# A change to a kernel

A Trainium2 kernel in raw Bass. Each change is traced through the code before it is run; then its result is given, and at the end why.

## The inputs

From the reference program:

~~~python
kernel_name = 'mk_hybrid_d1_jaxref_r8_972ff3'
~~~

The reference program's inputs, by name, type and shape:

~~~text
L0_attn_a_query: float32 [4, 512, 128]
L0_attn_a_W_qkv: float32 [384, 128]
L0_attn_a_b_qkv: float32 [384]
L0_attn_a_W_out: float32 [128, 128]
L0_attn_a_b_out: float32 [128]
L0_attn_a_weight_q: float32 [16, 3, 8]
L0_attn_a_weight_v: float32 [16, 3, 8]
L0_attn_b_Wq: float32 [128, 128]
L0_attn_b_bq: float32 [128]
L0_attn_b_Wk: float32 [128, 128]
L0_attn_b_bk: float32 [128]
L0_attn_b_Wv: float32 [128, 128]
L0_attn_b_bv: float32 [128]
L0_attn_b_Wo: float32 [128, 128]
L0_attn_b_bo: float32 [128]
L0_attn_b_Ws: float32 [16, 128]
L0_attn_b_bs: float32 [16]
L0_ffn_Wg: float32 [128, 8]
L0_ffn_W1: float32 [8, 128, 256]
L0_ffn_W2: float32 [8, 256, 128]
~~~

## The kernel

This version passes the check below. Parts that the changes do not touch are left out, as marked.

~~~python
from contextlib import ExitStack
import concourse.bass as bass
from concourse import mybir
F32 = mybir.dt.float32
F16 = mybir.dt.float16
BF16 = mybir.dt.bfloat16
ALU = mybir.AluOpType
ACT = mybir.ActivationFunctionType
AX_X = mybir.AxisListType.X
P = 128
B, L, D = 4, 512, 128
T = L // P
H, DH = 16, 8
GROUPS, HG = 4, 4
E, HID = 8, 256
HALVES = HID // P
N_GLOBAL = 64
K_TOP = L // 4
ROUNDS = K_TOP // 8
SLOT = 32
LN_EPS = 1e-5
SCALE = float(1.0 / (DH ** 0.5))
TAKEN = -3.0e38
OFF = -1.0e30
SHIFT = 24
LOCAL, GLOBAL, TOP = range(3)
BANDS = [(0, 16, 0), (16, 32, 1), (32, 64, 2), (64, 128, None)]
UNITS_Q = HG * (T + 2)
UNITS = HG * T + HG + HG // 2
ROWS = T + 2
PT_RING = 8
NG = B * GROUPS
class Steps:
    def __init__(self, eng, sem):
        self.eng, self.sem, self.n = eng, sem, 0
    def link(self, ins):
        self.n += 1
        ins.then_inc(self.sem, 1)
        self.eng.wait_ge(self.sem, self.n)
def key_range(t):
    return max(t - 1, 0), min(t + 1, T - 1) + 1
def q_units(r):
    return range(UNITS_Q * r // (T + 1), UNITS_Q * (r + 1) // (T + 1)) if r <= T else range(0)
def row_of(unit):
    g, u = divmod(unit, UNITS)
    return g * ROWS + min(u // HG, T + 1)
def shared_bank_uses():
    order = [("qk", 0), ("kv", 0), ("qk", 1), ("kv", 1), ("again", 0)]
    for g in range(NG):
        for r in range(ROWS):
            if g and r < 3:
                order.append(("norm", g - 1, r))
            order += [("tail", g // GROUPS - 1, k) for k in tail_at(g, r)]
        order += [("qk", g + 2)] * (g + 2 < NG) + [("again", g + 1)] * (g + 1 < NG) + [("kv", g + 2)] * (g + 2 < NG)
    order += [("norm", NG - 1, n) for n in range(3)] + [("tail", B - 1, k) for k in range(4)]
    uses = {}
    for u in order:
        uses[u] = len(uses)
    return uses
def tail_at(g, r):
    if g < GROUPS or r < T or g % GROUPS > 1:
        return ()
    return (2 * (g % GROUPS) + r - T,)
def build(nc, x, w_qv, w_out, haar, haar_inv, chan, rows, w_gate, w1, w2, w_qkv, w_s, w_o,
          ident, band_q, band_k, tri, iota, tie, kshift, out):
    ctx = ExitStack()
    with ctx:
        def sb(name, shape, dt=F32):
            return ctx.enter_context(nc.sbuf_tensor(name, shape, dt))
        def sem(name):
            return ctx.enter_context(nc.semaphore(name))
        WQV = sb("WQV", [P, 2 * D])
        WOUT = sb("WOUT", [P, D])
        HAAR = sb("HAAR", [P, P])
        HINV = sb("HINV", [P, P])
        CHAN = sb("CHAN", [P, 10])
        ROW = sb("ROW", [P, 5 * D])
        WG = sb("WG", [P, E])
        W1 = sb("W1", [P, E, HID])
        W2 = sb("W2", [P, E, HALVES, D])
        WQKV = sb("WQKV", [P, 3 * D])
        WS = sb("WS", [P, SLOT])
        WO = sb("WO", [P, D])
        IDENT = sb("IDENT", [P, P])
        BANDQ = sb("BANDQ", [P, 3 * P])
        BANDK = sb("BANDK", [P, 2, P], BF16)
# ... lines 87 to 89 left out
        IDB = sb("IDB", [P, P], BF16)
        IDH = sb("IDH", [P, P], F16)
        TRI = sb("TRI", [P, 2, P], BF16)
        IOTA = sb("IOTA", [P, P], BF16)
        TIE = sb("TIE", [P, E, E])
        KSH = sb("KSH", [P, 3])
        WPROD = sb("WPROD", [P, 3])
        BQV = sb("BQV", [P, 2])
        HALF = sb("HALF", [P, T])
        X = sb("X", [P, B * T, D])
        XNT_ALL = sb("XNT_ALL", [P, B * L])
        COMB = sb("COMB", [P, B * T, E])
        QKV = sb("QKV", [P, B * T, 3 * D])
        VG = sb("VG", [P, B, D])
        POS = sb("POS", [P, T, P])
        STAT = {n: sb(f"STAT_{n}", [P, T, 6]) for n in "agct"}
        MV = {n: sb(f"MV_{n}", [P, T, 2]) for n in "agct"}
        VE = {n: sb(f"VE_{n}", [P, T]) for n in "agct"}
        RSTD = {n: sb(f"RSTD_{n}", [P, T]) for n in "agct"}
        XN = {n: sb(f"XN_{n}", [P, T, D]) for n in "agct"}
        XB = [sb(f"XB{n}", [P, T, D]) for n in range(2)]
        HXT = sb("HXT", [P, L])
        QS = sb("QS", [P, L])
        VS = sb("VS", [P, L])
        PR = sb("PR", [P, L])
        CS = sb("CS", [P, L])
        GM = sb("GM", [P, T])
        GL = sb("GL", [P, T, E])
        GE = sb("GE", [P, T, E])
        GP = sb("GP", [P, T, E])
        GT = sb("GT", [P, T, E, E])
        GQ = sb("GQ", [P, T, E, E])
        GR = sb("GR", [P, T, E])
        RELU = [sb(f"RELU{n}", [P, L]) for n in range(4)]
        HID_T = [sb(f"HID{n}", [P, HALVES, L]) for n in range(2)]
        SC = sb("SC", [P, L])
        SW = sb("SW", [P, L])
        M8 = sb("M8", [P, 8])
        SEL = sb("SEL", [P, T, P], BF16)
        QST = [sb(f"QST{n}", [P, T, H, SLOT], F16) for n in range(2)]
        KST = [sb(f"KST{n}", [P, T, H, SLOT], F16) for n in range(2)]
        V32 = [sb(f"V32{n}", [P, T, H, SLOT]) for n in range(2)]
        VR = sb("VR", [P, T, H, DH])
        V3 = [sb(f"V3{n}", [P, T, H, 3, DH], BF16) for n in range(2)]
        VG2 = [sb(f"VG2{n}", [P, H // 2, SLOT]) for n in range(2)]
        OH = [sb(f"OH{n}", [P, HG, T, P], BF16) for n in range(2)]
        QT1 = [sb(f"QT1{n}", [P, L], F16) for n in range(2)]
        QT2 = sb("QT2", [P, L], F16)
        KT = [sb(f"KT{n}", [P, L], F16) for n in range(2)]
        KG = [sb(f"KG{n}", [P, N_GLOBAL], F16) for n in range(2)]
        KS = [sb(f"KS{n}", [P, K_TOP], F16) for n in range(2)]
        VSEL = [sb(f"VSEL{n}", [P, HG, SLOT]) for n in range(2)]
        MX = [sb(f"MX{n}", [P, T, HG]) for n in range(2)]
        JUNK = [sb(f"JUNK{n}", [P, 3 * P]) for n in range(2)]
        PT = [sb(f"PT{n}", [P, L]) for n in range(PT_RING)]
        OS = [sb(f"OS{n}", [P, L]) for n in range(3)]
        RD = sb("RD", [P, 3, T, HG])
        NRM = [sb(f"NRM{n}", [P, T, HG, DH]) for n in range(3)]
        AT = sb("AT", [P, T, D])
        ATT = CS
        BANK = [ctx.enter_context(nc.psum_tensor(f"BANK{n}", [P, 512], F32)) for n in range(8)]
        UP_BANK, DOWN_BANK = BANK[0:2], BANK[2:4]
        A_BANK, C_BANK = BANK[4:7], BANK[7]
        OUT_BANK = BANK[0:3]
        P2_BANK = BANK[3:5]
        P1_BANK = BANK[5:7]
        MISC = BANK[7]
        MISC16 = MISC[:, :].bitcast(F16)
        names = """first_in rest_in bias_ready consts_ready zeros_ready
            a_mv a_rstd a_xn a_haar a_haar_s a_qv a_qv_s a_prod a_coef a_coef_s a_back a_xb a_x1
            g_mv g_rstd g_xn g_t g_t_s g_logit g_sub g_exp g_comb
            c_mv c_rstd c_xn c_t c_t_s c_qkv c_stored
            sel_score sel_score_s sel_mask sel_t sel_t_s sel_pos sel_done
            stack stack_v onehot onehot_dve p1_done max_done max_all
            misc_full misc_free p2_done exp_done pv_done out_s att_done
            t_xb t_mv t_rstd t_xn t_exp t_comb stored dve_step pool_step""".split()
        S = {n: sem(n) for n in names}
        F = [{n: sem(f"ffn{f}_{n}") for n in ("up", "relu", "square", "square_act", "down", "acc")}
             for f in range(2)]
        USES = shared_bank_uses()
        def full(*use):
            return USES[use] + 1
        def free(*use):
            return USES[use]
        def seq(b):
            return slice(b * T, (b + 1) * T)
        def cols(b, t=None):
            return slice(b * L, (b + 1) * L) if t is None else slice(b * L + t * P, b * L + (t + 1) * P)
        def c_bank(c, t):
            return C_BANK if c < B - 1 else BANK[t]
        def heads(x):
            return x.rearrange("p t (h d) -> p t h d", h=H)
        block = ctx.enter_context(nc.Block())
        @block.sync
        def _(sp):
            for b in range(B):
                sp.dma_start(X[:, seq(b), :], x[:, seq(b), :]).then_inc(S["first_in"], 16)
                if b == 0:
                    for dst, src in ((HAAR[:, :], haar), (WQV[:, :], w_qv),
                                     (CHAN[:, :], chan), (ROW[:, :], rows), (WOUT[:, :], w_out),
                                     (HINV[:, :], haar_inv), (IDENT[:, :], ident), (WG[:, :], w_gate),
                                     (TIE[:, :, :], tie)):
                        sp.dma_start(dst, src).then_inc(S["first_in"], 16)
            for dst, src in ((W1[:, :, :], w1), (W2[:, :, :, :], w2), (WQKV[:, :], w_qkv),
                             (BANDK32[:, :], band_k), (TRI32[:, :], tri), (IOTA32[:, :], iota),
                             (WS[:, :], w_s), (WO[:, :], w_o), (BANDQ[:, :], band_q),
                             (KSH[:, :], kshift)):
                sp.dma_start(dst, src).then_inc(S["rest_in"], 16)
            for b in range(B):
                sp.wait_ge(F[1]["acc"], b * E + E)
                sp.dma_start(out[:, seq(b), :], X[:, seq(b), :]).then_inc(S["stored"], 16)
            sp.wait_ge(S["stored"], 16 * B)
        @block.gpsimd
        def _(pool):
            steps = Steps(pool, S["pool_step"])
            link = steps.link
            def rstd(n, b):
                pool.wait_ge(S[n + "_mv"], b + 1)
                link(nc.gpsimd.tensor_scalar(VE[n][:, :], MV[n][:, :, 1], LN_EPS, None, ALU.add))
                nc.gpsimd.tensor_tensor(RSTD[n][:, :], VE[n][:, :], HALF[:, :], ALU.pow).then_inc(S[n + "_rstd"], 1)
            def with_bias(b, row):
                bias = ROW[:, row * D:(row + 1) * D].unsqueeze(1).to_broadcast([P, T, D])
                return nc.gpsimd.tensor_tensor(XB[b % 2][:, :, :], X[:, seq(b), :], bias, ALU.add)
            def stacks(b):
                qst, kst = QST[b % 2], KST[b % 2]
                q, k = heads(QKV[:, seq(b), 0:D]), heads(QKV[:, seq(b), D:2 * D])
                nc.gpsimd.tensor_copy(qst[:, :, :, 0:DH], q)
                nc.gpsimd.tensor_copy(kst[:, :, :, 0:DH], k)
                nc.gpsimd.tensor_copy(qst[:, :, :, DH:2 * DH], q)
                link(nc.gpsimd.tensor_copy(kst[:, :, :, 2 * DH:3 * DH], k))
                nc.gpsimd.tensor_tensor(qst[:, :, :, 2 * DH:3 * DH], q, qst[:, :, :, 0:DH], ALU.subtract)
                nc.gpsimd.tensor_tensor(kst[:, :, :, DH:2 * DH], k, kst[:, :, :, 0:DH], ALU.subtract).then_inc(S["stack"], 1)
            def values(b):
                if b >= 2:
                    pool.wait_ge(S["pv_done"], (b - 1) * GROUPS * ROWS)
                with_bias(b, 4).then_inc(S["t_xb"], 1)
                v32, v3, vg2 = V32[b % 2], V3[b % 2], VG2[b % 2]
                v = heads(QKV[:, seq(b), 2 * D:3 * D])
                nc.gpsimd.tensor_copy(v32[:, :, :, 0:DH], v)
                link(nc.gpsimd.tensor_copy(v3[:, :, :, 0, :], v))
                link(nc.gpsimd.tensor_tensor(VR[:, :, :, :], v, v3[:, :, :, 0, :], ALU.subtract))
                link(nc.gpsimd.tensor_copy(v3[:, :, :, 1, :], VR[:, :, :, :]))
                nc.gpsimd.tensor_tensor(v3[:, :, :, 2, :], VR[:, :, :, :], v3[:, :, :, 1, :], ALU.subtract)
                even = QKV[0:64, b * T, 2 * D:3 * D].rearrange("p (m two d) -> p m two d", two=2, d=DH)[:, :, 0, :]
                odd = VG[64:128, b, :].rearrange("p (m two d) -> p m two d", two=2, d=DH)[:, :, 1, :]
                link(nc.gpsimd.tensor_copy(vg2[0:64, :, 0:DH], even))
                nc.gpsimd.tensor_copy(vg2[64:128, :, DH + 1:2 * DH + 1], odd).then_inc(S["stack_v"], 1)
                pool.wait_ge(S["stack_v"], b + 1)
            def onehot(g):
                if g >= 2:
                    pool.wait_ge(S["misc_full"], full("kv", g - 2))
                for i in range(HG):
                    c = g // GROUPS * SLOT + g % GROUPS * HG + i
                    for t in range(T):
                        last = nc.gpsimd.tensor_scalar(OH[g % 2][:, i, t, :], IOTA[:, :], POS[:, t, c:c + 1], None, ALU.is_equal)
                last.then_inc(S["onehot"], 1)
            def attended(g):
                pool.wait_ge(S["misc_free"], free("norm", g, 2) + 1)
                link(nc.gpsimd.tensor_tensor(NRM[0][:, :, :, :], NRM[0][:, :, :, :], NRM[1][:, :, :, :], ALU.add))
                c = g % GROUPS * HG * DH
                o = AT[:, :, c:c + HG * DH].rearrange("p t (i d) -> p t i d", i=HG)
                nc.gpsimd.tensor_tensor(o, NRM[0][:, :, :, :], NRM[2][:, :, :, :], ALU.add).then_inc(S["att_done"], 1)
            link(nc.gpsimd.memset(HALF[:, :], -0.5))
            rstd("a", 0)
            pool.wait_ge(S["first_in"], 16 * 13)
            with_bias(0, 0).then_inc(S["a_xb"], 1)
            rstd("g", 0)
# ... lines 257 to 260 left out
            for v32, vsel, vg2 in zip(V32, VSEL, VG2):
# ... lines 262 to 264 left out
                link(nc.gpsimd.memset(vg2[64:128, :, 2 * DH + 1:2 * DH + 2], 1.0))
            pool.wait_ge(S["rest_in"], 160)
            nc.gpsimd.tensor_copy(BANDK[:, :, :], BANDK32[:, :].rearrange("p (s i) -> p s i", s=2))
            nc.gpsimd.tensor_copy(TRI[:, :, :], TRI32[:, :].rearrange("p (s i) -> p s i", s=2))
            nc.gpsimd.tensor_copy(IOTA[:, :], IOTA32[:, :])
            nc.gpsimd.tensor_copy(IDB[:, :], IDENT[:, :])
            nc.gpsimd.tensor_copy(IDH[:, :], IDENT[:, :]).then_inc(S["consts_ready"], 1)
            pool.wait_ge(S["consts_ready"], 1)
            for b in range(B):
                if b + 1 < B:
                    with_bias(b + 1, 0).then_inc(S["a_xb"], 1)
                if b:
                    rstd("c", b - 1)
                if b + 1 < B:
                    rstd("g", b + 1)
                if b + 2 < B:
                    rstd("a", b + 2)
            rstd("c", B - 1)
            pool.wait_ge(S["c_stored"], B * (T + 1))
            stacks(0)
            values(0)
            pool.wait_ge(S["sel_done"], 1)
            onehot(1)
            onehot(2)
            for g in range(NG):
                b = g // GROUPS
                if g % GROUPS == 1 and b:
                    rstd("t", b - 1)
                if g + 3 < NG:
                    onehot(g + 3)
                if g:
                    attended(g - 1)
                if g % GROUPS == 1 and b + 1 < B:
                    values(b + 1)
            attended(NG - 1)
            rstd("t", B - 1)
        @block.scalar
        def _(act):
            def a_step(s, a):
                if s == 0:
                    act.wait_ge(S["a_haar"], a + 1)
                    nc.scalar.copy(HXT[:, :], A_BANK[0][:, :]).then_inc(S["a_haar_s"], 1)
                elif s == 1:
                    for n, dst in enumerate((QS, VS)):
                        act.wait_ge(S["a_qv"], 2 * a + n + 1)
                        src = A_BANK[1 + n][:, :].rearrange("p (t c) -> p t c", t=T)
                        dv = dst[:, :].rearrange("p (t c) -> p t c", t=T)
# ... lines 312 to 314 left out
                elif s == 2:
                    act.wait_ge(S["a_coef"], a + 1)
                    nc.scalar.copy(CS[:, :], A_BANK[0][:, :]).then_inc(S["a_coef_s"], 1)
                elif s == 5:
                    act.wait_ge(S["g_t"], a + 1)
                    nc.scalar.copy(XNT_ALL[:, cols(a)], A_BANK[2][:, :]).then_inc(S["g_t_s"], 1)
                elif s == 6:
                    act.wait_ge(S["g_sub"], a + 1)
                    nc.scalar.activation(GE[:, :, :], GL[:, :, :], ACT.Exp).then_inc(S["g_exp"], 1)
            def c_step(s, c):
                if s == 2:
                    act.wait_ge(S["c_t"], c + 1)
                    nc.scalar.copy(XNT_ALL[:, cols(c)], C_BANK[:, :]).then_inc(S["c_t_s"], 1)
            def tail(b, k):
                if k == 0:
                    act.wait_ge(S["misc_full"], full("tail", b, 0))
                    nc.scalar.activation(ATT[:, :], MISC[:, :], ACT.Copy, scale=1.0 / 3.0).then_inc(S["misc_free"], 1)
                elif k == 2:
                    act.wait_ge(S["misc_full"], full("tail", b, 2))
                    nc.scalar.copy(XNT_ALL[:, cols(b)], MISC[:, :]).then_inc(S["misc_free"], 1)
            def t_exp(b):
                act.wait_ge(S["misc_free"], free("tail", b, 3) + 1)
                nc.scalar.activation(GE[:, :, :], GL[:, :, :], ACT.Exp).then_inc(S["t_exp"], 1)
            def ffn(f, b, beside):
                s = F[f]
                def hidden(e):
                    for hh in range(HALVES):
                        u = (b * E + e) * HALVES + hh
                        act.wait_ge(s["up"], u + 1)
                        if e >= 2:
                            act.wait_ge(s["square_act" if hh else "square"], b * E + e - 1)
                        nc.scalar.activation(RELU[u % 4][:, :], UP_BANK[hh][:, :], ACT.Relu).then_inc(s["relu"], 1)
                    if e >= 2:
                        act.wait_ge(s["down"], b * E + e - 1)
                    act.wait_ge(s["relu"], u + 1)
                    nc.scalar.activation(HID_T[e % 2][:, 1, :], RELU[u % 4][:, :], ACT.Square).then_inc(s["square_act"], 1)
                hidden(0)
                for e in range(E):
                    if e + 1 < E:
                        hidden(e + 1)
                    beside(e)
            act.wait_ge(S["bias_ready"], 1)
            for s in range(7):
                a_step(s, 0)
            for b in range(B):
                def beside(e):
                    if b + 1 < B:
                        a_step(e, b + 1)
                    if b:
                        c_step(e, b - 1)
                ffn(0, b, beside)
            c_step(2, B - 1)
            act.wait_ge(S["sel_score"], 1)
            nc.scalar.activation(SC[:, :], BANK[5][:, :], ACT.Identity, bias=CHAN[:, 8:9]).then_inc(S["sel_score_s"], 1)
            def transposed_qk(g):
                act.wait_ge(S["misc_full"], full("qk", g))
                nc.scalar.copy(QT1[g % 2][:, :], MISC16[:, 0:L])
                nc.scalar.activation(KT[g % 2][:, :], MISC16[:, L:2 * L], ACT.Identity, bias=KSH[:, LOCAL:LOCAL + 1])
                nc.scalar.activation(KG[g % 2][:, :], MISC16[:, L:L + N_GLOBAL], ACT.Identity,
                                     bias=KSH[:, GLOBAL:GLOBAL + 1]).then_inc(S["misc_free"], 1)
            def transposed_again(g):
                act.wait_ge(S["misc_full"], full("again", g))
                nc.scalar.copy(QT2[:, :], MISC16[:, 0:L]).then_inc(S["misc_free"], 1)
            def probabilities(g, r):
                for n in range(HG // 2 if r == T + 1 else HG):
                    u = g * UNITS + r * HG + n
                    act.wait_ge(S["p2_done"], u + 1)
                    if u >= PT_RING:
                        act.wait_ge(S["pv_done"], row_of(u - PT_RING) + 1)
                    lo, hi = key_range(r) if r < T else (0, T)
                    w = (hi - lo) * P
                    nc.scalar.activation(PT[u % PT_RING][:, 0:w], P2_BANK[u % 2][:, 0:w], ACT.Exp,
                                         scale=SCALE).then_inc(S["exp_done"], 1)
            def outputs(g, n):
                act.wait_ge(S["pv_done"], g * ROWS + (T, T + 1, T + 2)[n])
                if g:
                    act.wait_ge(S["misc_full"], full("norm", g - 1, n))
                r = 64 if n == 2 else P
                nc.scalar.copy(OS[n][0:r, :], OUT_BANK[n][0:r, :]).then_inc(S["out_s"], 1)
# ... lines 394 to 413 left out
                def beside(e):
                    if b == 0 and e in (1, 4):
                        tail(B - 1, 0 if e == 1 else 2)
                    if b == 0 and e == 5:
                        t_exp(B - 1)
                ffn(1, b, beside)
        @block.vector
        def _(dve):
            steps = Steps(dve, S["dve_step"])
            link = steps.link
            def stats(n, b):
                for t in range(T):
                    last = nc.vector.bn_stats(STAT[n][:, t, :], X[:, b * T + t, :])
                link(last)
                for t in range(T):
                    last = nc.vector.bn_aggr(MV[n][:, t, :], STAT[n][:, t, :])
                last.then_inc(S[n + "_mv"], 1)
            def normalize(n, b):
                dve.wait_ge(S[n + "_rstd"], b + 1)
                for t in range(T):
                    last = nc.vector.tensor_scalar(XN[n][:, t, :], X[:, b * T + t, :], MV[n][:, t, 0:1],
                                                   RSTD[n][:, t:t + 1], ALU.subtract, ALU.mult)
                last.then_inc(S[n + "_xn"], 1)
            def gate_differences(logits, done):
                link(nc.vector.reduce_max(GM[:, :], logits, AX_X))
                nc.vector.tensor_tensor(GL[:, :, :], logits, GM[:, :].unsqueeze(2).to_broadcast([P, T, E]),
                                        ALU.subtract).then_inc(done, 1)
            def gate(n, b):
                dve.wait_ge(S[n + "_exp"], b + 1)
# ... lines 443 to 459 left out
            def a_step(s, a):
# ... lines 461 to 470 left out
                elif s == 3:
                    dve.wait_ge(S["a_back"], a + 1)
                    dve.wait_ge(S["a_xb"], a + 1)
                    nc.vector.tensor_tensor(X[:, seq(a), :], A_BANK[1][:, :].rearrange("p (t d) -> p t d", t=T),
                                            XB[a % 2][:, :, :], ALU.add).then_inc(S["a_x1"], 1)
                    dve.wait_ge(S["a_x1"], a + 1)
                    stats("g", a)
# ... lines 478 to 484 left out
            def c_step(s, c):
                if s == 0:
                    dve.wait_ge(F[0]["acc"], (c + 1) * E)
                    stats("c", c)
                elif s == 1:
                    normalize("c", c)
                elif 3 <= s < 3 + T:
                    t = s - 3
                    dve.wait_ge(S["c_qkv"], c * (T + 1) + (t + 1))
                    nc.vector.tensor_tensor(QKV[:, c * T + t, :], c_bank(c, t)[:, 0:3 * D], ROW[:, D:4 * D],
                                            ALU.add).then_inc(S["c_stored"], 1)
                elif s == 3 + T:
                    dve.wait_ge(S["c_qkv"], (c + 1) * (T + 1))
                    nc.vector.tensor_tensor(VG[64:128, c, :], c_bank(c, T)[64:128, 0:D], ROW[64:128, 3 * D:4 * D],
                                            ALU.add).then_inc(S["c_stored"], 1)
            def tail(b, k):
                if k == 1:
                    dve.wait_ge(S["misc_full"], full("tail", b, 1))
                    dve.wait_ge(S["t_xb"], b + 1)
                    nc.vector.tensor_tensor(X[:, seq(b), :], MISC[:, :].rearrange("p (t d) -> p t d", t=T), XB[b % 2][:, :, :],
                                            ALU.add).then_inc(S["misc_free"], 1)
                    dve.wait_ge(S["misc_free"], free("tail", b, 1) + 1)
                    stats("t", b)
                elif k == 2:
# ... lines 509 to 514 left out
            def ffn(f, b, beside):
                s = F[f]
                def square(e):
                    dve.wait_ge(s["relu"], (b * E + e) * HALVES + 1)
                    if e >= 2:
                        dve.wait_ge(s["down"], b * E + (e - 1))
                    r = RELU[(b * E + e) * HALVES % 4]
                    nc.vector.tensor_tensor(HID_T[e % 2][:, 0, :], r[:, :], r[:, :], ALU.mult).then_inc(s["square"], 1)
                square(0)
                for e in range(E):
                    if e + 1 < E:
                        square(e + 1)
                    dve.wait_ge(s["down"], b * E + (e + 1))
                    dve.wait_ge(s["acc"], b * E + e)
                    for t in range(T):
                        xt = X[:, b * T + t, :]
                        last = nc.vector.scalar_tensor_tensor(out=xt, in0=DOWN_BANK[e % 2][:, t * P:(t + 1) * P],
                                                              scalar=COMB[:, b * T + t, e:e + 1], in1=xt,
                                                              op0=ALU.mult, op1=ALU.add)
                    last.then_inc(s["acc"], 1)
                    beside(e)
            dve.wait_ge(S["first_in"], 16 * 13)
            stats("a", 0)
            nc.vector.tensor_tensor(WPROD[:, :], CHAN[:, 0:3], CHAN[:, 3:6], ALU.mult)
            nc.vector.tensor_scalar(BQV[:, :], CHAN[:, 6:8], float(8 ** 0.5), None, ALU.mult).then_inc(S["bias_ready"], 1)
            dve.wait_ge(S["bias_ready"], 1)
            normalize("a", 0)
# ... lines 542 to 545 left out
                def beside(e):
                    if b + 1 < B:
                        a_step(e, b + 1)
                        if e == 7:
                            dve.wait_ge(S["g_comb"], b + 2)
                    if b:
                        c_step(e, b - 1)
                    if b + 2 < B and e == 5:
                        stats("a", b + 2)
                    if b + 2 < B and e == 6:
                        normalize("a", b + 2)
# ... lines 557 to 563 left out
            for n in range(ROUNDS):
# ... lines 565 to 567 left out
                if n == 2:
                    for s in range(3, 4 + T):
                        c_step(s, B - 1)
            nc.vector.tensor_scalar(SC[:, :], SW[:, :], TAKEN, None, ALU.is_equal).then_inc(S["sel_mask"], 1)
            dve.wait_ge(S["sel_t"], 1)
            nc.vector.tensor_copy(SEL[:, :, :], BANK[1][:, :].rearrange("p (t s) -> p t s", t=T)).then_inc(S["sel_t_s"], 1)
# ... lines 574 to 577 left out
            dve.wait_ge(S["consts_ready"], 1)
            for i in range(HG):
                for t in range(T):
                    last = nc.vector.tensor_scalar(OH[0][:, i, t, :], IOTA[:, :], POS[:, t, i:i + 1], None, ALU.is_equal)
            last.then_inc(S["onehot_dve"], 1)
            def stacks(b):
                qst, kst = QST[b % 2], KST[b % 2]
                q, k = heads(QKV[:, seq(b), 0:D]), heads(QKV[:, seq(b), D:2 * D])
                if b >= 2:
                    nc.vector.memset(qst[:, :, :, SHIFT:SHIFT + 3], 0.0)
                nc.vector.tensor_copy(qst[:, :, :, 0:DH], q)
                nc.vector.tensor_copy(kst[:, :, :, 0:DH], k)
                nc.vector.tensor_copy(qst[:, :, :, DH:2 * DH], q)
                link(nc.vector.tensor_copy(kst[:, :, :, 2 * DH:3 * DH], k))
                nc.vector.tensor_tensor(qst[:, :, :, 2 * DH:3 * DH], q, qst[:, :, :, 0:DH], ALU.subtract)
                nc.vector.tensor_tensor(kst[:, :, :, DH:2 * DH], k, kst[:, :, :, 0:DH], ALU.subtract).then_inc(S["stack"], 1)
            def gathered_kv(g):
                dve.wait_ge(S["misc_full"], full("kv", g))
                nc.vector.tensor_scalar(KS[g % 2][:, :], MISC[:, 0:K_TOP], KSH[:, TOP:TOP + 1], None, ALU.add)
                nc.vector.reduce_sum(VSEL[g % 2][:, :, 0:DH],
                                     MISC[:, K_TOP:K_TOP + HG * 3 * DH].rearrange("p (i s d) -> p i d s", i=HG, s=3),
                                     AX_X).then_inc(S["misc_free"], 1)
            def maximum(g, w):
                i, t = divmod(w, T + 2)
                v = g * UNITS_Q + w
                qst, h = QST[g // GROUPS % 2], g % GROUPS * HG + i
                dve.wait_ge(S["p1_done"], v + 1)
                if t < T:
                    lo, hi = key_range(t)
                    n, off = (hi - lo) * P, (lo - t + 1) * P
                    if v >= 2:
                        dve.wait_ge(S["max_done"], v - 1)
                    nc.vector.tensor_tensor_reduce(
                        out=JUNK[v % 2][:, 0:n], in0=P1_BANK[v % 2][:, 0:n], in1=BANDQ[:, off:off + n],
                        scale=1.0, scalar=OFF, op0=ALU.add, op1=ALU.max,
                        accum_out=MX[g % 2][:, t, i:i + 1]).then_inc(S["max_done"], 1)
                elif t == T:
                    nc.vector.reduce_max(qst[:, :, h, SHIFT + TOP], P1_BANK[v % 2][:, :].rearrange("p (t s) -> p t s", t=T),
                                         AX_X).then_inc(S["max_done"], 1)
                else:
                    nc.vector.reduce_max(qst[:, :, h, SHIFT + GLOBAL],
                                         P1_BANK[v % 2][:, 0:T * N_GLOBAL].rearrange("p (t s) -> p t s", t=T),
                                         AX_X).then_inc(S["max_done"], 1)
            def maxima_in(g):
                dve.wait_ge(S["max_done"], (g + 1) * UNITS_Q)
                c = g % GROUPS * HG
                nc.vector.tensor_copy(QST[g // GROUPS % 2][:, :, c:c + HG, SHIFT + LOCAL], MX[g % 2][:, :, :]).then_inc(S["max_all"], 1)
            def divide(g, n):
                dve.wait_ge(S["misc_full"], full("norm", g, n))
# ... lines 627 to 634 left out
                else:
# ... lines 636 to 641 left out
                    for a in range(2):
                        last = nc.vector.tensor_tensor(o[:, :, :, a, :], w[:, :, :, a, 0:DH],
                                                       rd[:, :, :, a].unsqueeze(3).to_broadcast([P, T, 2, DH]), ALU.mult)
                last.then_inc(S["misc_free"], 1)
            for g in range(2):
                gathered_kv(g)
# ... lines 648 to 673 left out
                def beside(e):
                    if b == 0:
                        k = {2: 1, 3: 2, 5: 3, 6: 4}.get(e)
                        if k:
                            tail(B - 1, k)
# ... lines 679 to 684 left out
        def _(pe):
            mm = nc.tensor.matmul
            def transposes(dst, src):
                for t in range(T):
                    last = nc.tensor.transpose(dst[:, t * P:(t + 1) * P], src[:, t, :], IDENT[:, :])
                return last
            def gating(dst, b):
                for t in range(T):
                    last = mm(dst[:, t * E:(t + 1) * E], XNT_ALL[:, cols(b, t)], WG[:, :], start=True, stop=True)
                return last
            def a_step(s, a):
# ... lines 696 to 701 left out
                elif s == 1:
                    pe.wait_ge(S["a_haar_s"], a + 1)
                    for n in range(2):
                        mm(A_BANK[1 + n][:, :], WQV[:, n * D:(n + 1) * D], HXT[:, :], start=True, stop=True).then_inc(S["a_qv"], 1)
                elif s == 2:
                    pe.wait_ge(S["a_prod"], a + 1)
# ... lines 708 to 710 left out
                elif s == 3:
                    pe.wait_ge(S["a_coef_s"], a + 1)
                    mm(A_BANK[1][:, :], HINV[:, :], CS[:, :], start=True, stop=True).then_inc(S["a_back"], 1)
                elif s == 5:
                    pe.wait_ge(S["g_xn"], a + 1)
# ... lines 716 to 736 left out
            def tail(b, k):
                pe.wait_ge(S["misc_free"], free("tail", b, k))
                if k == 0:
                    pe.wait_ge(S["att_done"], (b + 1) * GROUPS)
# ... lines 741 to 750 left out
            def ffn(f, b, beside):
                s = F[f]
                def up(e):
                    for hh in range(HALVES):
                        u = (b * E + e) * HALVES + hh
                        if u >= 2:
                            pe.wait_ge(s["relu"], u - 1)
                        mm(UP_BANK[hh][:, :], W1[:, e, hh * P:(hh + 1) * P], XNT_ALL[:, cols(b)],
                           start=True, stop=True).then_inc(s["up"], 1)
                up(0)
                for e in range(E):
# ... lines 762 to 766 left out
                    if b * E + e >= 2:
                        pe.wait_ge(s["acc"], b * E + e - 1)
                    for t in range(T):
                        for hh in range(HALVES):
# ... lines 771 to 779 left out
                def beside(e):
                    if b + 1 < B:
                        a_step(e, b + 1)
                    if b:
                        c_step(e, b - 1)
# ... lines 785 to 788 left out
            last.then_inc(S["sel_score"], 1)
            pe.wait_ge(F[0]["acc"], B * E)
            for s in range(3, 4 + T):
                c_step(s, B - 1)
# ... lines 793 to 804 left out
            def transpose_stack(dst, src, g):
                c = g % GROUPS * HG
                for t in range(T):
                    last = nc.tensor.transpose(dst[:, t * P:(t + 1) * P], src[:, t, c:c + HG, :].rearrange("p h c -> p (h c)"),
                                               IDH[:, :])
                return last
            def transpose_qk(g):
                pe.wait_ge(S["stack"], g // GROUPS + 1)
                pe.wait_ge(S["misc_free"], free("qk", g))
                transpose_stack(MISC16[:, 0:L], QST[g // GROUPS % 2], g)
                transpose_stack(MISC16[:, L:2 * L], KST[g // GROUPS % 2], g).then_inc(S["misc_full"], 1)
            def transpose_again(g):
                pe.wait_ge(S["max_all"], g + 1)
                pe.wait_ge(S["misc_free"], free("again", g))
                transpose_stack(MISC16[:, 0:L], QST[g // GROUPS % 2], g).then_inc(S["misc_full"], 1)
            def gather_kv(g):
                pe.wait_ge(S["stack_v"], g // GROUPS + 1)
                if g == 0:
                    pe.wait_ge(S["onehot_dve"], 1)
                else:
                    pe.wait_ge(S["onehot"], g)
                pe.wait_ge(S["misc_free"], free("kv", g))
                par, c = g // GROUPS % 2, g % GROUPS * HG
                for t in range(T):
                    for i in range(HG):
                        mm(MISC[32 * i:32 * i + 32, 0:K_TOP], KST[par][:, t, c + i, :], OH[g % 2][:, i, t, :],
                           start=(t == 0), stop=(t == T - 1))
                for i in range(HG):
                    for t in range(T):
                        last = mm(MISC[:, K_TOP + i * 24:K_TOP + (i + 1) * 24], OH[g % 2][:, i, t, :],
                                  V3[par][:, t, c + i, :, :].rearrange("p s d -> p (s d)"), start=(t == 0), stop=(t == T - 1))
                last.then_inc(S["misc_full"], 1)
            def p1(g, w):
                i, t = divmod(w, T + 2)
                v = g * UNITS_Q + w
                r = slice(32 * i, 32 * i + 32)
                if v >= 2:
                    pe.wait_ge(S["max_done"], v - 1)
                bank = P1_BANK[v % 2]
                q = QT1[g % 2]
                if t < T:
                    lo, hi = key_range(t)
                    last = mm(bank[:, 0:(hi - lo) * P], q[r, t * P:(t + 1) * P], KT[g % 2][r, lo * P:hi * P], start=True, stop=True)
                else:
                    k, n = (KS[g % 2], K_TOP) if t == T else (KG[g % 2], N_GLOBAL)
                    for s in range(T):
                        last = mm(bank[:, s * n:(s + 1) * n], q[r, s * P:(s + 1) * P], k[r, :], start=True, stop=True)
                last.then_inc(S["p1_done"], 1)
            def p2(g, r, n):
                u = g * UNITS + r * HG + n
                bank = P2_BANK[u % 2]
                if u >= 2:
                    pe.wait_ge(S["exp_done"], u - 1)
                rows = slice(32 * n, 32 * n + 32)
                if r < T:
                    lo, hi = key_range(r)
                    first = True
                    for side, q in ((0, r - 1), (1, r + 1)):
                        if lo <= q < hi:
                            mm(bank[:, (q - lo) * P:(q - lo + 1) * P], IDB[:, :], BANDK[:, side, :],
                               start=first, stop=False, skip_group_check=True)
                            first = False
                    last = mm(bank[:, 0:(hi - lo) * P], KT[g % 2][rows, r * P:(r + 1) * P], QT2[rows, lo * P:hi * P],
                              start=False, stop=True, skip_group_check=True)
                elif r == T:
                    last = mm(bank[:, :], KS[g % 2][rows, :], QT2[rows, :], start=True, stop=True)
                else:
                    for a in range(2):
                        rows = slice(32 * (2 * n + a), 32 * (2 * n + a) + 32)
                        last = mm(bank[64 * a:64 * a + 64, :], KG[g % 2][rows, :], QT2[rows, :], start=True, stop=True)
                last.then_inc(S["p2_done"], 1)
            def pv(g, r):
                count = HG // 2 if r == T + 1 else HG
                u = g * UNITS + r * HG
                pe.wait_ge(S["exp_done"], u + count)
                if r in (0, T, T + 1) and g:
                    pe.wait_ge(S["out_s"], 3 * (g - 1) + max(r - T + 1, 0) + 1)
                par = g // GROUPS % 2
                for n in range(count):
                    pt = PT[(u + n) % PT_RING]
                    h = g % GROUPS * HG + n
                    if r < T:
                        lo, hi = key_range(r)
                        last = mm(OUT_BANK[0][32 * n:32 * n + 32, lo * P:hi * P], V32[par][:, r, h, :], pt[:, 0:(hi - lo) * P],
                                  start=(r == 0), stop=(r == T - 1), skip_group_check=True)
                    elif r == T:
                        last = mm(OUT_BANK[1][32 * n:32 * n + 32, :], VSEL[g % 2][:, n, :], pt[:, :], start=True, stop=True)
                    else:
                        last = mm(OUT_BANK[2][32 * n:32 * n + 32, :], VG2[par][:, g % GROUPS * HG // 2 + n, :], pt[:, :],
                                  start=True, stop=True)
                last.then_inc(S["pv_done"], 1)
            def norm(g, n):
                pe.wait_ge(S["out_s"], 3 * g + n + 1)
                pe.wait_ge(S["misc_free"], free("norm", g, n))
                r = 64 if n == 2 else P
                for t in range(T):
                    last = nc.tensor.transpose(MISC[:, t * r:(t + 1) * r], OS[n][0:r, t * P:(t + 1) * P], IDENT[0:r, 0:r])
                last.then_inc(S["misc_full"], 1)
            pe.wait_ge(S["sel_done"], 1)
            for g in range(2):
                transpose_qk(g)
                gather_kv(g)
            pe.wait_ge(S["misc_free"], free("qk", 1))
            for w in range(UNITS_Q):
                p1(0, w)
            transpose_again(0)
            pe.wait_ge(S["misc_free"], free("again", 0) + 1)
            for g in range(NG):
                for r in range(ROWS):
                    count = HG // 2 if r == T + 1 else HG
                    beside = q_units(r) if g + 1 < NG else ()
                    for n in range(count):
                        if r == 0 and n == 0 and g:
                            pe.wait_ge(S["misc_free"], free("again", g) + 1)
                        p2(g, r, n)
                        for w in beside[len(beside) * n // count:len(beside) * (n + 1) // count]:
# ... lines 921 to 936 left out
            for b in range(B):
                def beside(e):
                    if b == 0:
                        k = {1: 0, 2: 1, 4: 2, 5: 3}.get(e)
                        if k is not None:
                            tail(B - 1, k)
                if b == B - 1:
                    pe.wait_ge(S["misc_free"], free("tail", B - 1, 3) + 1)
                ffn(1, b, beside)
def kernel(**inputs):
# ... lines 947 to 950 left out
    A, M, W = "L0_attn_a_", "L0_attn_b_", "L0_ffn_"
    f32 = np.float32
    def per_channel(w):
        return w.transpose(0, 2, 1).reshape(D, -1)
# ... lines 955 to 968 left out
    for level, first in ((3, 0), (3, 16), (2, 32), (1, 64)):
# ... lines 970 to 996 left out
    args = {n: nc.dram_tensor(n, v.shape, mybir.dt.from_np(v.dtype), kind="ExternalInput").ap()
            for n, v in arrays.items()}
    out = nc.dram_tensor("out", (B * L, D), F32, kind="ExternalOutput").ap()
# ... lines 1000 to 1004 left out
~~~

## The check

Each version is built for the chip and then run in the instruction-level simulator with its race detector on. The run must end, and the outputs must be finite and agree with the reference within bounds. A version can fail by a data race, a semaphore race, a deadlock, NaN or inf, wrong values, a read of memory that it has not written, or a refusal by the build. The simulator fills memory that was never written with NaN and refuses most reads of bytes that still belong to an earlier tile.

## Change 1, to the kernel above

~~~diff
--- before.py
+++ after.py
@@ -20,6 +20,8 @@
 SLOT = 32
 LN_EPS = 1e-5
 SCALE = float(1.0 / (DH ** 0.5))
+KW = L + N_GLOBAL + K_TOP
+KG0, KS0 = L, L + N_GLOBAL
 TAKEN = -3.0e38
 OFF = -1.0e30
 SHIFT = 24
@@ -135,9 +137,9 @@
         OH = [sb(f"OH{n}", [P, HG, T, P], BF16) for n in range(2)]
         QT1 = [sb(f"QT1{n}", [P, L], F16) for n in range(2)]
         QT2 = sb("QT2", [P, L], F16)
-        KT = [sb(f"KT{n}", [P, L], F16) for n in range(2)]
-        KG = [sb(f"KG{n}", [P, N_GLOBAL], F16) for n in range(2)]
-        KS = [sb(f"KS{n}", [P, K_TOP], F16) for n in range(2)]
+        KALL = [sb(f"KALL{n}", [P, KW], F16) for n in range(2)]
+        KZ = [[r[:, :].bitcast(F16) for r in RELU],
+              [HID_T[i // 2][:, i % 2, :].bitcast(F16) for i in range(HG)]]
         VSEL = [sb(f"VSEL{n}", [P, HG, SLOT]) for n in range(2)]
         MX = [sb(f"MX{n}", [P, T, HG]) for n in range(2)]
         JUNK = [sb(f"JUNK{n}", [P, 3 * P]) for n in range(2)]
@@ -160,13 +162,17 @@
             g_mv g_rstd g_xn g_t g_t_s g_logit g_sub g_exp g_comb
             c_mv c_rstd c_xn c_t c_t_s c_qkv c_stored
             sel_score sel_score_s sel_mask sel_t sel_t_s sel_pos sel_done
-            stack stack_v onehot onehot_dve p1_done max_done max_all
+            heads_zero keys_in0 keys_in1 top_keys_in0 top_keys_in1 stack stack_v onehot onehot_dve p1_done max_done max_all
             misc_full misc_free p2_done exp_done pv_done out_s att_done
             t_xb t_mv t_rstd t_xn t_exp t_comb stored dve_step pool_step""".split()
         S = {n: sem(n) for n in names}
         F = [{n: sem(f"ffn{f}_{n}") for n in ("up", "relu", "square", "square_act", "down", "acc")}
              for f in range(2)]
+        KEYS_IN = [S["keys_in0"], S["keys_in1"]]
+        TOP_KEYS_IN = [S["top_keys_in0"], S["top_keys_in1"]]
         USES = shared_bank_uses()
+        def spread_done(g):
+            return 16 * HG * (g // 2 + 1)
         def full(*use):
             return USES[use] + 1
         def free(*use):
@@ -195,6 +201,16 @@
                              (WS[:, :], w_s), (WO[:, :], w_o), (BANDQ[:, :], band_q),
                              (KSH[:, :], kshift)):
                 sp.dma_start(dst, src).then_inc(S["rest_in"], 16)
+            sp.wait_ge(S["heads_zero"], 1)
+            def spread(g, lo, hi, done):
+                for i in range(HG):
+                    r = slice(32 * i, 32 * i + 32)
+                    sp.dma_start(KZ[g % 2][i][r, lo:hi], KALL[g % 2][r, lo:hi]).then_inc(done, 16)
+            for g in range(NG):
+                sp.wait_ge(S["misc_free"], free("qk", g) + 1)
+                spread(g, 0, KS0, KEYS_IN[g % 2])
+                sp.wait_ge(S["misc_free"], free("kv", g) + 1)
+                spread(g, KS0, KW, TOP_KEYS_IN[g % 2])
             for b in range(B):
                 sp.wait_ge(F[1]["acc"], b * E + E)
                 sp.dma_start(out[:, seq(b), :], X[:, seq(b), :]).then_inc(S["stored"], 16)
@@ -281,6 +297,11 @@
                     rstd("a", b + 2)
             rstd("c", B - 1)
             pool.wait_ge(S["c_stored"], B * (T + 1))
+            pool.wait_ge(F[0]["acc"], B * E)
+            for par in range(2):
+                for i in range(HG):
+                    last = nc.gpsimd.memset(KZ[par][i].bitcast(F32), 0.0)
+            last.then_inc(S["heads_zero"], 1)
             stacks(0)
             values(0)
             pool.wait_ge(S["sel_done"], 1)
@@ -368,9 +389,11 @@
             nc.scalar.activation(SC[:, :], BANK[5][:, :], ACT.Identity, bias=CHAN[:, 8:9]).then_inc(S["sel_score_s"], 1)
             def transposed_qk(g):
                 act.wait_ge(S["misc_full"], full("qk", g))
+                if g >= 2:
+                    act.wait_ge(KEYS_IN[g % 2], spread_done(g - 2))
                 nc.scalar.copy(QT1[g % 2][:, :], MISC16[:, 0:L])
-                nc.scalar.activation(KT[g % 2][:, :], MISC16[:, L:2 * L], ACT.Identity, bias=KSH[:, LOCAL:LOCAL + 1])
-                nc.scalar.activation(KG[g % 2][:, :], MISC16[:, L:L + N_GLOBAL], ACT.Identity,
+                nc.scalar.activation(KALL[g % 2][:, 0:L], MISC16[:, L:2 * L], ACT.Identity, bias=KSH[:, LOCAL:LOCAL + 1])
+                nc.scalar.activation(KALL[g % 2][:, KG0:KS0], MISC16[:, L:L + N_GLOBAL], ACT.Identity,
                                      bias=KSH[:, GLOBAL:GLOBAL + 1]).then_inc(S["misc_free"], 1)
             def transposed_again(g):
                 act.wait_ge(S["misc_full"], full("again", g))
@@ -593,7 +616,9 @@
                 nc.vector.tensor_tensor(kst[:, :, :, DH:2 * DH], k, kst[:, :, :, 0:DH], ALU.subtract).then_inc(S["stack"], 1)
             def gathered_kv(g):
                 dve.wait_ge(S["misc_full"], full("kv", g))
-                nc.vector.tensor_scalar(KS[g % 2][:, :], MISC[:, 0:K_TOP], KSH[:, TOP:TOP + 1], None, ALU.add)
+                if g >= 2:
+                    dve.wait_ge(TOP_KEYS_IN[g % 2], spread_done(g - 2))
+                nc.vector.tensor_scalar(KALL[g % 2][:, KS0:KW], MISC[:, 0:K_TOP], KSH[:, TOP:TOP + 1], None, ALU.add)
                 nc.vector.reduce_sum(VSEL[g % 2][:, :, 0:DH],
                                      MISC[:, K_TOP:K_TOP + HG * 3 * DH].rearrange("p (i s d) -> p i d s", i=HG, s=3),
                                      AX_X).then_inc(S["misc_free"], 1)
@@ -837,25 +862,27 @@
             def p1(g, w):
                 i, t = divmod(w, T + 2)
                 v = g * UNITS_Q + w
-                r = slice(32 * i, 32 * i + 32)
                 if v >= 2:
                     pe.wait_ge(S["max_done"], v - 1)
                 bank = P1_BANK[v % 2]
-                q = QT1[g % 2]
+                q, k = QT1[g % 2], KZ[g % 2][i]
                 if t < T:
+                    if w == 0:
+                        pe.wait_ge(KEYS_IN[g % 2], spread_done(g))
                     lo, hi = key_range(t)
-                    last = mm(bank[:, 0:(hi - lo) * P], q[r, t * P:(t + 1) * P], KT[g % 2][r, lo * P:hi * P], start=True, stop=True)
+                    last = mm(bank[:, 0:(hi - lo) * P], q[:, t * P:(t + 1) * P], k[:, lo * P:hi * P], start=True, stop=True)
                 else:
-                    k, n = (KS[g % 2], K_TOP) if t == T else (KG[g % 2], N_GLOBAL)
+                    if w == T:
+                        pe.wait_ge(TOP_KEYS_IN[g % 2], spread_done(g))
+                    first, n = (KS0, K_TOP) if t == T else (KG0, N_GLOBAL)
                     for s in range(T):
-                        last = mm(bank[:, s * n:(s + 1) * n], q[r, s * P:(s + 1) * P], k[r, :], start=True, stop=True)
+                        last = mm(bank[:, s * n:(s + 1) * n], q[:, s * P:(s + 1) * P], k[:, first:first + n], start=True, stop=True)
                 last.then_inc(S["p1_done"], 1)
             def p2(g, r, n):
                 u = g * UNITS + r * HG + n
                 bank = P2_BANK[u % 2]
                 if u >= 2:
                     pe.wait_ge(S["exp_done"], u - 1)
-                rows = slice(32 * n, 32 * n + 32)
                 if r < T:
                     lo, hi = key_range(r)
                     first = True
@@ -864,14 +891,14 @@
                             mm(bank[:, (q - lo) * P:(q - lo + 1) * P], IDB[:, :], BANDK[:, side, :],
                                start=first, stop=False, skip_group_check=True)
                             first = False
-                    last = mm(bank[:, 0:(hi - lo) * P], KT[g % 2][rows, r * P:(r + 1) * P], QT2[rows, lo * P:hi * P],
+                    last = mm(bank[:, 0:(hi - lo) * P], KZ[g % 2][n][:, r * P:(r + 1) * P], QT2[:, lo * P:hi * P],
                               start=False, stop=True, skip_group_check=True)
                 elif r == T:
-                    last = mm(bank[:, :], KS[g % 2][rows, :], QT2[rows, :], start=True, stop=True)
+                    last = mm(bank[:, :], KZ[g % 2][n][:, KS0:KW], QT2[:, :], start=True, stop=True)
                 else:
                     for a in range(2):
-                        rows = slice(32 * (2 * n + a), 32 * (2 * n + a) + 32)
-                        last = mm(bank[64 * a:64 * a + 64, :], KG[g % 2][rows, :], QT2[rows, :], start=True, stop=True)
+                        last = mm(bank[64 * a:64 * a + 64, :], KZ[g % 2][2 * n + a][:, KG0:KS0], QT2[:, :],
+                                  start=True, stop=True)
                 last.then_inc(S["p2_done"], 1)
             def pv(g, r):
                 count = HG // 2 if r == T + 1 else HG
~~~

### Trace

1. The hunks, in order.
   - Constants: KW = 512+64+128 = 704, KG0 = 512, KS0 = 576.
   - Buffers: KT, KG and KS become `KALL` (2 x [128, 704] F16). `KZ[par][i]` are F16 views of RELU (par 0) and of HID_T halves (par 1).
   - Semaphores: heads_zero, keys_in0/1, top_keys_in0/1, and `spread_done(g)`.
   - SP: after heads_zero, four DMAs per group for columns 0:576 and four for 576:704, from KALL to KZ.
   - Pool: a wait on F[0]["acc"], then eight memsets of KZ.
   - ScalarE and VectorE: key writes go to KALL behind new waits for g >= 2.
   - PE: p1 and p2 read KZ over 128 partitions instead of 32-row slices.

2. Sizes. A RELU tile is 512 F32 = 2048 bytes a partition, so 1024 F16 columns, and 704 fit. `HID_T[i // 2][:, i % 2, :]` is also 512 F32, and i = 0..3 gives four distinct halves. KALL takes 2 x 1408 = 2816 bytes; the removed tiles took 2 x (1024+128+256) = 2816. Space is unchanged.

3. Do the Pool memsets collide with FFN 0? `pool.wait_ge(F[0]["acc"], B * E)` is 32, the final acc increment. That increment follows the wait on `s["down"]` for the last expert, whose matmuls read HID_T, made from RELU by the squares on VectorE and ScalarE. PE's own waits before down are partly in left-out lines, but they belong to a part that the diff does not touch. All earlier readers and writers of these bytes are therefore finished. Up to these memsets Pool itself depends on nothing that needs heads_zero, so no cycle starts here.

4. Does one increment cover eight memsets? Only the last has `then_inc(S["heads_zero"], 1)`. Each Q7 core takes its instructions in FIFO order on its own 16 partitions, and the Trainium skill's GPSIMD Engine Reference states that completion needs all eight cores, with writes landed. The last memset's completion therefore implies the other seven. `bitcast(F32)` restores 512 F32 columns, so all 2048 bytes are zeroed, the gap 704..1023 included.

5. The sources of the DMAs. For g = 0, SP waits for misc_free 1 (qk 0). ScalarE raises it on its third instruction, after writing `KALL[0][:, 0:L]` and `[:, KG0:KS0]` in its strict FIFO. Columns 0:576 are thus written. Then misc_free 2 (kv 0): VectorE raises it on the reduce after writing 576:704. For g = 1 the values are 3 and 4. Each use of MISC on PE waits for the preceding free count, so these counts rise one use at a time and cannot be met by another use's increment.

6. The DMA operands. Each copies 32 partitions of F16, 1152 or 256 contiguous bytes a row, SBUF to SBUF on SP, with no cast; the partitions lie in dim 0. Head i copies rows 32i..32i+31 into the same rows of `KZ[g % 2][i]`, so the other 96 rows stay zero through all groups.

7. The completion counts. Four DMAs x 16 = 64 per group and parity. `spread_done(0)` = 64, `spread_done(1)` = 64 on the other semaphore, `spread_done(8)` = 320, `spread_done(15)` = 512. The DMA page warns that DMAs in flight on one semaphore make an intermediate count meaningless. Can group g+2 mix into g's count? SP issues g+2 only after misc_free of qk g+2, which ScalarE raises after `act.wait_ge(KEYS_IN[g % 2], spread_done(g - 2))`, with its g being this g+2. The earlier 64 have all landed. VectorE's TOP wait does the same for the top keys. Each wait names a full sum, so no partial count passes.

8. Is KALL overwritten under a DMA? For g = 2, ScalarE waits for keys_in0 >= 64 before writing 0:576 of KALL[0]; VectorE waits for top_keys_in0 >= 64 before 576:704. Those counts mean the reads of group 0 are finished. The two engines write disjoint columns.

9. Is KZ overwritten while PE reads it? Spread g+2 follows the misc_full of qk g+2, raised by PE transposes. `shared_bank_uses` puts qk g+2 after all rows of group g, hence after p2(g, ...). The calls on PE lie in lines 921 to 936, which are left out; the printed order list fixes their place. PE matmuls complete in program order, so p2(g) has read KZ before the transpose completes. The top columns come later still, behind kv g+2.

10. Are PE's reads after the DMAs? p1(g, 0) waits for KEYS_IN, and w = T = 4 waits for TOP_KEYS_IN. w = 5 is the global unit, in the first range; w = 6..23 run after both waits. p2(g) comes after all of p1(g): p1(0) is before the loop and p1(g+1) is spread over group g. The zero rows are ordered too, from memset through heads_zero, SP and the DMA.

11. A possible cycle: does SP wait on something behind p1? For p1(0, 4), TOP keys 0 needs misc_free 2, from gathered_kv(0), which VectorE issues before its maxima. SP next waits for qk 1 and kv 1, both transposed or gathered by PE before p1(0). In the steady state qk g+1 and kv g+1 are ordered at the end of group g-1, ahead of p1(g+1) inside group g. The new ScalarE and VectorE waits concern group g-2, already consumed by p1. The chain only goes backwards in program order.

12. Values and operands. The contraction now runs over 128 rows: head i's 32 rows against its keys, the rest against zeros. QT1 and QT2 are copied on all 128 partitions from transposes of 4 x 32 slots, and the old code used each of those rows for one head or another, so nothing unwritten is newly multiplied. For the global case, output partitions 0:64 and 64:128 are separate column tiles with 64 weight columns; `start=True` in one does not touch the other's quadrants. The band matmul still opens the group with IDB and the product adds on.

13. FFN 1 takes RELU and HID_T back. ScalarE's first RELU write waits for `s["up"]`, and that matmul is after the attention work on PE; VectorE's write to HID_T waits for relu. All KZ reads are then complete, and the last spreads landed before those reads. The out DMAs come later on SP's queue and wait for FFN 1 anyway.

14. No fault is left. The riskiest access is PE's 128-row read of `KZ` in memory borrowed from FFN 0. It is closed by `pool.wait_ge(F[0]["acc"], B * E)` and `pe.wait_ge(KEYS_IN[g % 2], spread_done(g))`. The remaining doubt sits in the left-out PE and VectorE loop lines. The forecast is a pass.

Verdict before the run: it passes the check (chance of passing: 87 in 100).

### Result

The version passed the check.

## Why change 1 passed

A near version failed with a semaphore race:

~~~text
SemaphoreRace: PE (I-6035) waits for semaphore $142 keys_in >= 64, which can be met by SP (I-77) (incremented it to 16), SP (I-78) (incremented it to 32), SP (I-79) (incremented it to 48), SP (I-80) (incremented it to 64) and also by SP (I-87) (incremented it to 80), SP (I-88) (incremented it to 96), SP (I-89) (incremented it to 112), SP (I-90) (incremented it to 128): on hardware the wait may pass after either.
~~~

From that version to this one:

~~~diff
--- before.py
+++ after.py
@@ -163,5 +163,5 @@
             c_mv c_rstd c_xn c_t c_t_s c_qkv c_stored
             sel_score sel_score_s sel_mask sel_t sel_t_s sel_pos sel_done
-            heads_zero keys_in top_keys_in stack stack_v onehot onehot_dve p1_done max_done max_all
+            heads_zero keys_in0 keys_in1 top_keys_in0 top_keys_in1 stack stack_v onehot onehot_dve p1_done max_done max_all
             misc_full misc_free p2_done exp_done pv_done out_s att_done
             t_xb t_mv t_rstd t_xn t_exp t_comb stored dve_step pool_step""".split()
@@ -169,5 +169,9 @@
         F = [{n: sem(f"ffn{f}_{n}") for n in ("up", "relu", "square", "square_act", "down", "acc")}
              for f in range(2)]
+        KEYS_IN = [S["keys_in0"], S["keys_in1"]]
+        TOP_KEYS_IN = [S["top_keys_in0"], S["top_keys_in1"]]
         USES = shared_bank_uses()
+        def spread_done(g):
+            return 16 * HG * (g // 2 + 1)
         def full(*use):
             return USES[use] + 1
@@ -205,7 +209,7 @@
             for g in range(NG):
                 sp.wait_ge(S["misc_free"], free("qk", g) + 1)
-                spread(g, 0, KS0, S["keys_in"])
+                spread(g, 0, KS0, KEYS_IN[g % 2])
                 sp.wait_ge(S["misc_free"], free("kv", g) + 1)
-                spread(g, KS0, KW, S["top_keys_in"])
+                spread(g, KS0, KW, TOP_KEYS_IN[g % 2])
             for b in range(B):
                 sp.wait_ge(F[1]["acc"], b * E + E)
@@ -387,5 +391,5 @@
                 act.wait_ge(S["misc_full"], full("qk", g))
                 if g >= 2:
-                    act.wait_ge(S["keys_in"], 16 * HG * (g - 1))
+                    act.wait_ge(KEYS_IN[g % 2], spread_done(g - 2))
                 nc.scalar.copy(QT1[g % 2][:, :], MISC16[:, 0:L])
                 nc.scalar.activation(KALL[g % 2][:, 0:L], MISC16[:, L:2 * L], ACT.Identity, bias=KSH[:, LOCAL:LOCAL + 1])
@@ -614,5 +618,5 @@
                 dve.wait_ge(S["misc_full"], full("kv", g))
                 if g >= 2:
-                    dve.wait_ge(S["top_keys_in"], 16 * HG * (g - 1))
+                    dve.wait_ge(TOP_KEYS_IN[g % 2], spread_done(g - 2))
                 nc.vector.tensor_scalar(KALL[g % 2][:, KS0:KW], MISC[:, 0:K_TOP], KSH[:, TOP:TOP + 1], None, ALU.add)
                 nc.vector.reduce_sum(VSEL[g % 2][:, :, 0:DH],
@@ -865,10 +869,10 @@
                 if t < T:
                     if w == 0:
-                        pe.wait_ge(S["keys_in"], 16 * HG * (g + 1))
+                        pe.wait_ge(KEYS_IN[g % 2], spread_done(g))
                     lo, hi = key_range(t)
                     last = mm(bank[:, 0:(hi - lo) * P], q[:, t * P:(t + 1) * P], k[:, lo * P:hi * P], start=True, stop=True)
                 else:
                     if w == T:
-                        pe.wait_ge(S["top_keys_in"], 16 * HG * (g + 1))
+                        pe.wait_ge(TOP_KEYS_IN[g % 2], spread_done(g))
                     first, n = (KS0, K_TOP) if t == T else (KG0, N_GLOBAL)
                     for s in range(T):
~~~

The easiest break was the count behind `pe.wait_ge(KEYS_IN[g % 2], spread_done(g))`. Before p1(0) starts, PE has already issued `transpose_qk` and `gather_kv` for groups 0 and 1. SP may therefore send group 1's four key DMAs while PE waits for group 0's 64.

In the near version both groups raised `keys_in`. The message names I-77 to I-80 (to 64) and I-87 to I-90 (to 128). Reading them as groups 0 and 1 is likely, since the code issues four top-key DMAs between them. Increments of either set could fill 64 while a group 0 slice was still landing. The rule is in the message, "on hardware the wait may pass after either". The Trainium skill's DMA page agrees: one semaphore per in-flight slot, not one per stream.

Here `spread(g, 0, KS0, KEYS_IN[g % 2])` gives neighbouring groups different semaphores. The next user of the same one is g+2. Its spread needs qk g+2 freed, and ScalarE frees that only after `act.wait_ge(KEYS_IN[g % 2], spread_done(g - 2))`, which is group g's full sum. By the printed bank order, qk g+2 also follows group g's rows on PE, so PE has passed its own wait. `TOP_KEYS_IN` does the same for the top keys. A chip run of either version is not run.

The trace in hindsight. The forecast was right. Step 7 decided it: `spread_done(0)` and `spread_done(1)` are both 64 on different semaphores, and g+2 cannot mix into g's count. Steps 9 and 11 supply the rest, the PE order of qk g+2 against group g and the early transposes of g+1. The recounts hold: 704 columns, 2816 bytes on both sides, `spread_done(8)` 320, `spread_done(15)` 512, w up to 23. Step 14 ranks the borrowed memory as riskiest and cites the `KEYS_IN` wait, though the near failure lay in that wait's counting. Steps 3, 9, 11 and 14 leaned partly on left-out lines. The pass settles those doubts for the simulator, not for the chip.

To carry over. When a change adds DMAs for two alternating buffers, check whether the next group's DMAs can be issued both before the current group's wait has passed and before the increments it counts have all arrived. If they can, and the wait counts the current group alone, the two buffers need separate semaphores, with each reuse ordered after the earlier full count or after the wait for it.
